# A change to a kernel

A Trainium2 kernel in raw Bass. Each change is traced through the code before it is run; then its result is given, and at the end why.

## The inputs

From the reference program:

~~~python
kernel_name = 'mk_seq_postln_d1_jaxref_r4_740e70'
_drawn_inputs = setup_inputs
def setup_inputs(seed: int=0):
    np.random.seed(seed)
    _w = jnp.asarray
    def _L0_attn_setup():
        import jax, jax.numpy as jnp
        import numpy as np
        import math
        N, S, E, H = (4, 1024, 256, 16)
        D = E // H
        key = jax.random.key(seed)
        ks = jax.random.split(key, 9)
        w = 1.0 / math.sqrt(E)
        mk = lambda k, shape: jax.random.normal(k, shape, jnp.float32) * w
        return {'x': jax.random.normal(ks[0], (N, S, E), jnp.float32), 'Wq': mk(ks[1], (E, E)), 'bq': mk(ks[2], (E,)), 'Wk': mk(ks[3], (E, E)), 'bk': mk(ks[4], (E,)), 'Wv': mk(ks[5], (E, E)), 'bv': mk(ks[6], (E,)), 'Wo': mk(ks[7], (E, E)), 'bo': mk(ks[8], (E,))}
    _L0_attn_in = _L0_attn_setup()
    def _L0_ffn_setup():
        import jax, jax.numpy as jnp
        import numpy as np
        DIM = 256
        def _reference_tuple_inner(x, W_r, W_k, W_v, mu_r, mu_k):
            B, T, C = x.shape
            x_prev = jnp.concatenate([jnp.zeros((B, 1, C), x.dtype), x[:, :-1, :]], axis=1)
            xr = mu_r * x + (1.0 - mu_r) * x_prev
            xk = mu_k * x + (1.0 - mu_k) * x_prev
            r = jax.nn.sigmoid(jnp.einsum('btc,dc->btd', xr, W_r))
            k = jnp.einsum('btc,dc->btd', xk, W_k)
            k_act = jnp.square(jax.nn.relu(k))
            out = r * jnp.einsum('btc,dc->btd', k_act, W_v)
            new_state = x[:, -1, :]
            return (out, new_state)
        key = jax.random.key(seed)
        ks = jax.random.split(key, 6)
        B, T, C = (8, 512, DIM)
        x = jax.random.normal(ks[0], (B, T, C), dtype=jnp.float32)
        s = 1.0 / np.sqrt(C)
        W_r = jax.random.uniform(ks[1], (C, C), jnp.float32, -s, s)
        W_k = jax.random.uniform(ks[2], (C, C), jnp.float32, -s, s)
        W_v = jax.random.uniform(ks[3], (C, C), jnp.float32, -s, s)
        mu_r = jax.random.uniform(ks[4], (C,), jnp.float32)
        mu_k = jax.random.uniform(ks[5], (C,), jnp.float32)
        return {'x': x, 'W_r': W_r, 'W_k': W_k, 'W_v': W_v, 'mu_r': mu_r, 'mu_k': mu_k}
    _L0_ffn_in = _L0_ffn_setup()
    _d = {'L0_attn_x': _L0_attn_in['x'], 'L0_attn_Wq': _L0_attn_in['Wq'], 'L0_attn_bq': _L0_attn_in['bq'], 'L0_attn_Wk': _L0_attn_in['Wk'], 'L0_attn_bk': _L0_attn_in['bk'], 'L0_attn_Wv': _L0_attn_in['Wv'], 'L0_attn_bv': _L0_attn_in['bv'], 'L0_attn_Wo': _L0_attn_in['Wo'], 'L0_attn_bo': _L0_attn_in['bo'], 'L0_ffn_W_r': _L0_ffn_in['W_r'], 'L0_ffn_W_k': _L0_ffn_in['W_k'], 'L0_ffn_W_v': _L0_ffn_in['W_v'], 'L0_ffn_mu_r': _L0_ffn_in['mu_r'], 'L0_ffn_mu_k': _L0_ffn_in['mu_k']}
    _x0 = _d['L0_attn_x']
    _d['L0_attn_x'] = jax.random.normal(jax.random.fold_in(jax.random.key(seed), 1), (4, 2048, 256), dtype=_x0.dtype)
    del _x0
    return _d
def setup_inputs(seed=0):
    import zlib
    import numpy as np
    out = dict(_drawn_inputs(seed))
    spreads = {}
    factors = {'L0_attn_bq': 3.104, 'L0_attn_bk': 3.17, 'L0_ffn_W_r': 3.186, 'L0_ffn_mu_r': 6.419}
    for name, (base, spread) in spreads.items():
        noise = np.random.default_rng([zlib.crc32(name.encode()), seed]).standard_normal(out[name].shape)
        drawn = base * np.exp(spread * noise) if base else spread * noise
        out[name] = jnp.asarray(drawn.astype(out[name].dtype))
    for name, factor in factors.items():
        out[name] = (out[name] * factor).astype(out[name].dtype)
    return out
~~~

## The kernel

This version passes the check below. Parts that the changes do not touch are left out, as marked.

~~~python
from contextlib import ExitStack
import concourse.bass as bass
from concourse import mybir
ALU = mybir.AluOpType
ACT = mybir.ActivationFunctionType
AX = mybir.AxisListType
F32, BF16 = mybir.dt.float32, mybir.dt.bfloat16
ds = bass.ds
P = 128
BATCH, SEQ, E, HEADS = 4, 2048, 256, 16
D = E // HEADS
ECH = E // P
SLICE = 2 * P
SLICES = BATCH * SEQ // SLICE
LAG = SEQ // SLICE
TOK = P // HEADS
GROUPS = SLICE // TOK
OCT = 8
OCTS = GROUPS // OCT
BLOCKS = 6
Q_BLOCKS = ((0, 3), (1, 2), (2, 1))
PARTS_K = BLOCKS * D
# ... lines 23 to 26 left out
DMA = 16
def build(nc, x_tok, x_t, wqk_t, wv_t, wo_t, wr_t, wkk_t, wvv_t, b_qk, bv, bo, mu_r, mu_k, out):
    parts_dram = nc.dram_tensor("parts_dram", [SLICES, 2, 3, E, SLICE], BF16).ap()
    v_dram = nc.dram_tensor("v_dram", [SLICES, HEADS, SLICE, D], F32).ap()
    heads_out = nc.dram_tensor("heads_out", [BATCH + 1, HEADS, SEQ, D], F32).ap()
    with ExitStack() as ctx:
        def sb(name, shape, dt=F32):
            return ctx.enter_context(nc.sbuf_tensor(name, shape, dt))
        def ps(name, banks=1):
            return ctx.enter_context(nc.psum_tensor(name, [P, 512 * banks], F32))
        def sem(name):
            return ctx.enter_context(nc.semaphore(name))
# ... lines 39 to 44 left out
        ident = sb("ident", [P, P])
# ... lines 46 to 48 left out
        credit = sb("credit", [P, 9])
        xt = [sb(f"xt{i}", [P, ECH, SLICE]) for i in range(2)]
        full = [sb(f"full{j}", [P, ECH, SLICE]) for j in range(2)]
        rest = [sb(f"rest{j}", [P, ECH, SLICE]) for j in range(2)]
        parts = sb("parts", [P, 2, 3, ECH, SLICE], BF16)
# ... lines 54 to 65 stand in the diff
        attn_t = sb("attn_t", [P, ECH, SLICE])
        xrow = sb("xrow", [P, 2, E])
        xb = sb("xb", [P, 2, E])
        z = sb("z", [P, 2, E])
        stats = sb("stats", [P, 2, 6])
# ... lines 71 to 77 stand in the diff
        xr = sb("xr", [P, ECH, SLICE])
        xk = sb("xk", [P, ECH, SLICE])
        gate_tanh = sb("gate_tanh", [P, 2, E])
        k_relu = sb("k_relu", [P, ECH, SLICE])
        k_act = sb("k_act", [P, ECH, SLICE])
        gated = sb("gated", [P, 2, E])
        z2 = sb("z2", [P, 2, E])
        stats2 = sb("stats2", [P, 2, 6])
        mean_var2 = sb("mean_var2", [P, 2, 2])
        var_eps2 = sb("var_eps2", [P, 2])
        rstd2 = sb("rstd2", [P, 2])
        y = sb("y", [P, 2, E])
        s_ps = [ps(f"s_ps{i}", 2) for i in range(2)]
        pv_ps = ps("pv_ps")
        bank_a, bank_b, bank_c = ps("bank_a"), ps("bank_b"), ps("bank_c")
        consts_loaded, zeroed, scaled, tables = sem("consts_loaded"), sem("zeroed"), sem("scaled"), sem("tables")
        x_loaded = [sem(f"x_loaded{i}") for i in range(2)]
        q_ready, q_taken, k_ready, k_taken = sem("q_ready"), sem("q_taken"), sem("k_ready"), sem("k_taken")
        v_ready, v_taken = sem("v_ready"), sem("v_taken")
        hi_done, rest_done, mid_done, lo_done = sem("hi_done"), sem("rest_done"), sem("mid_done"), sem("lo_done")
        parts_stored, v_stored = sem("parts_stored"), sem("v_stored")
        qk_loaded = [sem(f"qk_loaded{i}") for i in range(2)]
        v_loaded = [sem(f"v_loaded{i}") for i in range(2)]
# ... lines 101 to 128 stand in the diff
        def _(sp):
            def load_x(a, i):
                sp.dma_start(xt[i][:, :, :], x_t.rearrange("(c p) n -> p c n", p=P)[:, :, ds(a * SLICE, SLICE)]
                             ).then_inc(x_loaded[i], DMA)
            def store_v(a):
                sp.wait_ge(v_taken, a + 1)
                for t in range(2):
                    sp.dma_start(v_dram[a][:, t * P:(t + 1) * P, :].rearrange("h p d -> p h d"),
                                 v_sb[:, t, :].rearrange("p (h d) -> p h d", d=D)).then_inc(v_stored, DMA)
            def store_parts(a):
                sp.wait_ge(lo_done, 2 * a + 2)
                sp.dma_start(parts_dram[a].rearrange("j r (c p) n -> p (j r c) n", p=P),
                             parts[:, :, :, :, :].rearrange("p j r c n -> p (j r c) n")).then_inc(parts_stored, DMA)
            def load_qkv(a, i):
# ... lines 143 to 153 stand in the diff
            def load_finish(c):
                rows = heads_out[c >> 3].rearrange("h s d -> (h s d)").rearrange("(r f) -> r f", f=E)
                sp.dma_start(yrow[:, :, :], rows[ds((c & 7) * SLICE, SLICE), :].rearrange("(t p) f -> p t f", p=P)
                             ).then_inc(y_loaded, DMA)
                if not (isinstance(c, int) and c == 0):
                    sp.wait_ge(xb_ready, c)
                sp.dma_start(xrow[:, :, :], x_tok[ds(c * SLICE, SLICE), :].rearrange("(t p) f -> p t f", p=P)
                             ).then_inc(x_rows_loaded, DMA)
            def store_y(c):
                sp.wait_ge(y_ready, 2 * (c + 1))
                sp.dma_start(out[ds(c * SLICE, SLICE), :].rearrange("(t p) f -> p t f", p=P), y[:, :, :]
                             ).then_inc(y_stored, DMA)
# ... lines 166 to 173 left out
            load_x(1, 1)
            for a in range(2):
                store_v(a)
                store_parts(a)
                load_qkv(a, a)
# ... lines 179 to 221 stand in the diff
        def _(pe):
            def rows_by(dst, lhs, name, ready):
                for i in range(2):
                    for c in range(ECH):
                        mm = nc.tensor.matmul(dst[:, i * E:(i + 1) * E], lhs[:, c, i * P:(i + 1) * P], w[name][:, c, :],
                                              start=(c == 0), stop=(c == ECH - 1))
                mm.then_inc(ready, 1)
            def columns_by(dst, rhs, name, first, ready):
                for f in range(ECH):
                    for c in range(ECH):
                        mm = nc.tensor.matmul(dst[:, f * SLICE:(f + 1) * SLICE],
                                              w[name][:, c, first + f * P:first + (f + 1) * P], rhs[:, c, 0:SLICE],
                                              start=(c == 0), stop=(c == ECH - 1))
                mm.then_inc(ready, 1)
            def to_columns(dst, src, ready):
                for ch in range(ECH):
                    for t in range(2):
                        mm = nc.tensor.transpose(dst[:, ch * SLICE + t * P:ch * SLICE + (t + 1) * P],
                                                 src[:, t, ch * P:(ch + 1) * P], ident[:, :])
                mm.then_inc(ready, 1)
            def group_of(t, i, gr):
                return t[i][:, :, :].rearrange("p h (t g) -> p (h t) g", g=GROUPS)[:, :, gr]
            def score_rows(i, o):
                for j in range(OCT):
                    gr = o * OCT + j
                    mm = nc.tensor.matmul(s_ps[o % 2][:, j * P:(j + 1) * P], group_of(qp, i, gr), group_of(kp, i, gr),
                                          start=True, stop=True)
                mm.then_inc(rows_ready, 1)
            def score_columns(i, o):
                for j in range(OCT):
                    gr = o * OCT + j
                    dst = s_ps[o % 2][:, j * P:(j + 1) * P]
# ... lines 254 to 268 stand in the diff
                for o in which:
                    if o >= 2:
                        pe.wait_ge(max_done, OCTS * a + o - 1)
                    score_rows(i, o)
            pe.wait_ge(consts_loaded, N_CONST_DMAS * DMA)
            pe.wait_ge(scaled, 3)
            for a in range(2):
# ... lines 276 to 279 left out
                if a:
                    pe.wait_ge(q_taken, 2)
                columns_by(bank_a, xt[a], "wqk", 0, q_ready)
                if a:
                    pe.wait_ge(k_taken, 2)
                columns_by(bank_b, xt[a], "wqk", E, k_ready)
# ... lines 286 to 364 stand in the diff
                return ((g >> 1) + 1) * DMA
# ... lines 366 to 386 stand in the diff
                act.wait_ge(ready, a + 1)
                act.wait_ge(rest_done, 2 * a + j + 1)
                for ch in range(ECH):
                    nc.scalar.activation(full[j][:, ch, :], src[:, ch * SLICE:(ch + 1) * SLICE], ACT.Identity,
                                         bias=b_col[:, j * ECH + ch:j * ECH + ch + 1]).then_inc(taken, 1)
                act.wait_ge(parts_stored, (a + 1) * DMA)
                act.wait_ge(taken, 2 * (a + 1))
                nc.scalar.activation(parts[:, j, 0, :, :], full[j][:, :, :], ACT.Copy).then_inc(hi_done, 1)
            def middle(a, j):
                act.wait_ge(rest_done, 2 * a + j + 3)
# ... lines 397 to 403 stand in the diff
            def take_x1_t(c):
                act.wait_ge(xt_ready, c + 1)
                act.wait_ge(carry_ready, c + 1)
                nc.scalar.activation(x1_t[:, :, 1:1 + SLICE], bank_a[:, :].rearrange("p (c n) -> p c n", c=ECH), ACT.Copy
                                     ).then_inc(xt_taken, 1)
# ... lines 409 to 414 stand in the diff
            act.wait_ge(scaled, 3)
            for a in range(2):
                take_projection(a, 0, bank_a, q_ready, q_taken)
# ... lines 418 to 452 stand in the diff
                dve.wait_ge(v_ready, a + 1)
                dve.wait_ge(v_stored, (a + 1) * 2 * DMA)
                bias = bv_row[:, :].rearrange("p (o f) -> p o f", o=1).broadcast_to([P, 2, E])
                nc.vector.tensor_tensor(v_sb[:, :, :], bank_c[:, :].rearrange("p (t f) -> p t f", t=2), bias, ALU.add
                                        ).then_inc(v_taken, 1)
# ... lines 458 to 461 left out
            def lows(a, j):
                dve.wait_ge(mid_done, 2 * a + j + 1)
                nc.vector.tensor_tensor(parts[:, j, 2, :, :], rest[j][:, :, :], parts[:, j, 1, :, :], ALU.subtract
                                        ).then_inc(lo_done, 1)
            def maxes(a, which):
                for o in which:
                    dve.wait_ge(rows_ready, OCTS * a + o + 1)
                    nc.vector.tensor_reduce(maxima[:, o * OCT:(o + 1) * OCT],
                                            s_ps[o % 2][:, :].rearrange("p (g n) -> p g n", g=OCT), AX.X, ALU.max
                                            ).then_inc(max_done, 1)
            def max_split(a):
                dve.wait_ge(max_done, OCTS * (a + 1))
                nc.vector.tensor_copy(max_parts[:, 0, :], maxima[:, :]).then_inc(maxp_step, 1)
                dve.wait_ge(maxp_step, 4 * a + 1)
                nc.vector.tensor_tensor(max_rest[:, :], maxima[:, :], max_parts[:, 0, :], ALU.subtract).then_inc(maxp_step, 1)
                dve.wait_ge(maxp_step, 4 * a + 2)
                nc.vector.tensor_copy(max_parts[:, 1, :], max_rest[:, :]).then_inc(maxp_step, 1)
# ... lines 479 to 492 stand in the diff
                    nc.vector.bn_stats(stats_t[:, t, :], src[:, t, :]).then_inc(step, 1)
                dve.wait_ge(step, c * 5 + 2)
                nc.vector.memset(ve[:, :], 0.0)
                for t in range(2):
                    nc.vector.bn_aggr(mv[:, t, :], stats_t[:, t, :]).then_inc(step, 1)
                dve.wait_ge(step, c * 5 + 4)
                nc.vector.tensor_scalar(ve[:, :], mv[:, :, 1], EPS, None, ALU.add).then_inc(step, 1)
            def take_o(c):
# ... lines 501 to 504 left out
                moments(z, stats, mean_var, var_eps, ln1_step, c)
            def normalise(src, mv, rs, dst, rstd_ready, ready, c):
                dve.wait_ge(rstd_ready, c + 1)
                for t in range(2):
                    nc.vector.tensor_scalar(dst[:, t, :], src[:, t, :], mv[:, t, 0:1], rs[:, t:t + 1],
# ... lines 510 to 527 stand in the diff
                dve.wait_ge(y_stored, (c + 1) * DMA)
                normalise(z2, mean_var2, rstd2, y, ln2_rstd, y_ready, c)
            for t in (ident, ident_h):
                nc.vector.memset(t[:, :], 0.0).then_inc(zeroed, 1)
            nc.vector.memset(select[:, :, :], 0.0).then_inc(zeroed, 1)
# ... lines 533 to 539 stand in the diff
            nc.vector.tensor_scalar(b_col[:, 0:ECH], b_col[:, 0:ECH], SCALE, None, ALU.mult).then_inc(scaled, 1)
            for a in range(2):
                take_v(a)
                for j in range(2):
                    rests(a, j)
                for j in range(2):
# ... lines 546 to 584 stand in the diff
                pool.wait_ge(x_rows_loaded, (c + 1) * DMA)
                pool.wait_ge(z_ready, c + 1)
                bias = bo_row[:, :].rearrange("p (o f) -> p o f", o=1).broadcast_to([P, 2, E])
                nc.gpsimd.tensor_tensor(xb[:, :, :], xrow[:, :, :], bias, ALU.add).then_inc(xb_ready, 1)
            def carry_in(c):
                nc.gpsimd.tensor_copy(x1_t[:, :, 0:1], carry[:, :, ds(c & 7, 1)]).then_inc(carry_ready, 1)
            def rsqrt(dst, src, step, ready, c):
                pool.wait_ge(step, (c + 1) * 5)
                nc.gpsimd.tensor_tensor(dst[:, :], src[:, :], minus_half[:, :], ALU.pow).then_inc(ready, 1)
            def differ(c):
# ... lines 595 to 606 stand in the diff
            nc.gpsimd.memset(carry[:, :, :], 0.0).then_inc(tables, 1)
            pool.wait_ge(zeroed, 9)
            tables_done = 1
            for t in (ident, ident_h):
# ... lines 611 to 620 left out
            for i in range(2):
                for t, fill in ((qp, 0.0), (kp, 1.0)):
                    rows = t[i][PARTS_K:ROWS, :, :].rearrange("r h (t g) -> r h t g", t=TOK)
                    pool.wait_ge(tables, tables_done)
                    nc.gpsimd.affine_select(out=rows, in_=rows, compare_op=ALU.not_equal, fill=fill, base=0,
                                            pattern=[[0, HEADS], [-1, TOK], [0, GROUPS]], channel_multiplier=1
# ... lines 627 to 639 stand in the diff
    import concourse.bacc as bacc
    from concourse.bass_utils import run_bass_kernel_spmd
    def by_width(a):
        return a.reshape(HEADS, D, -1).swapaxes(0, 1).reshape(a.shape)
    x = np.ascontiguousarray(L0_attn_x).reshape(BATCH * SEQ, E)
# ... lines 645 to 660 left out
~~~

## The check

Each version is built for the chip and then run in the instruction-level simulator with its race detector on. The run must end, and the outputs must be finite and agree with the reference within bounds. A version can fail by a data race, a semaphore race, a deadlock, NaN or inf, wrong values, a read of memory that it has not written, or a refusal by the build. The simulator fills memory that was never written with NaN and refuses most reads of bytes that still belong to an earlier tile.

## Change 1, to the kernel above

~~~diff
--- before.py
+++ after.py
@@ -54,12 +54,13 @@
         v_sb = sb("v_sb", [P, 2, E])
         qp = [sb(f"qp{i}", [ROWS, HEADS, SLICE], BF16) for i in range(2)]
         kp = [sb(f"kp{i}", [ROWS, HEADS, SLICE], BF16) for i in range(2)]
-        vp = [sb(f"vp{i}", [P, GROUPS, D + 1]) for i in range(2)]
+        vp = [sb(f"vp{i}", [P, GROUPS, 2 * D]) for i in range(2)]
         maxima = sb("maxima", [P, GROUPS])
         max_rest = sb("max_rest", [P, GROUPS])
         max_parts = sb("max_parts", [P, 3, GROUPS], BF16)
         max_t = sb("max_t", [PARTS_K, P], BF16)
         probs = [sb(f"probs{o}", [P, OCT, P]) for o in range(OCTS)]
+        weighed_t = sb("weighed_t", [P, 2, P])
         inv_sum = sb("inv_sum", [P, GROUPS])
         attn = sb("attn", [P, GROUPS, D])
         yrow = sb("yrow", [P, 2, E])
@@ -71,7 +72,7 @@
         mean_var = sb("mean_var", [P, 2, 2])
         var_eps = sb("var_eps", [P, 2])
         rstd = sb("rstd", [P, 2])
-        x1 = sb("x1", [P, 2, E])
+        x1 = [sb(f"x1_{i}", [P, 2, E]) for i in range(2)]
         x1_t = sb("x1_t", [P, ECH, 1 + SLICE])
         carry = sb("carry", [P, ECH, LAG + 1])
         diff = sb("diff", [P, ECH, SLICE])
@@ -101,28 +102,36 @@
         rows_ready, max_done, maxp_step = sem("rows_ready"), sem("max_done"), sem("maxp_step")
         mt_ready, mt_taken = sem("mt_ready"), sem("mt_taken")
         cols_ready, exp_done, pv_ready = sem("cols_ready"), sem("exp_done"), sem("pv_ready")
+        weighed, weighed_taken = sem("weighed"), sem("weighed_taken")
         inv_done, attn_done, attn_stored = sem("inv_done"), sem("attn_done"), [sem(f"attn_stored{h}") for h in range(2)]
         y_loaded, x_rows_loaded, xb_ready = sem("y_loaded"), sem("x_rows_loaded"), sem("xb_ready")
         yt_ready, yt_taken, o_ready, z_ready = sem("yt_ready"), sem("yt_taken"), sem("o_ready"), sem("z_ready")
         ln1_step, ln1_rstd, x1_ready = sem("ln1_step"), sem("ln1_rstd"), sem("x1_ready")
-        xt_ready, xt_taken, carry_ready = sem("xt_ready"), sem("xt_taken"), sem("carry_ready")
+        xt_ready, xt_taken = sem("xt_ready"), sem("xt_taken")
+        carry_ready, carry_saved = sem("carry_ready"), sem("carry_saved")
         diff_ready, mix_ready = sem("diff_ready"), sem("mix_ready")
         r_ready, r_taken, kk_ready, kk_taken = sem("r_ready"), sem("r_taken"), sem("kk_ready"), sem("kk_taken")
         kact_ready, vv_ready, vv_taken, z2_ready = sem("kact_ready"), sem("vv_ready"), sem("vv_taken"), sem("z2_ready")
         ln2_step, ln2_rstd, y_ready, y_stored = sem("ln2_step"), sem("ln2_rstd"), sem("y_ready"), sem("y_stored")
         N_CONST_DMAS = 6 + 2 + 3
-        N_LOAD_DMAS = 6
+        N_LOAD_DMAS = 3 + BLOCKS
         N_TABLES = 10
         block = ctx.enter_context(nc.Block())
         def loops(engine, body):
             with engine.Fori(0, LAG // 2) as m:
                 for i in range(2):
-                    body(2 * m + i, i, True, True, False)
-            with engine.Fori(LAG // 2, SLICES // 2 - 1) as m:
+                    body(2 * m + i, i, True, True, False, False)
+            body(LAG, 0, True, True, True, False)
+            body(LAG + 1, 1, True, True, True, True)
+            with engine.Fori(LAG // 2 + 1, SLICES // 2 - 1) as m:
                 for i in range(2):
-                    body(2 * m + i, i, True, True, True)
-            body(SLICES - 2, 0, False, True, True)
-            body(SLICES - 1, 1, False, False, True)
+                    body(2 * m + i, i, True, True, True, True)
+            body(SLICES - 2, 0, False, True, True, True)
+            body(SLICES - 1, 1, False, False, True, True)
+        def last_slices(engine, body):
+            with engine.Fori((SLICES - LAG) // 2, SLICES // 2) as m:
+                for i in range(2):
+                    body(2 * m + i, i)
         def flat(t):
             return t[:, :, :].rearrange("p a b -> p (a b)")
         @block.sync
@@ -143,11 +152,12 @@
                 sp.wait_ge(parts_stored, (a + 2) * DMA)
                 row = 0
                 for part, n in Q_BLOCKS:
-                    q = parts_dram[a, 0, part].rearrange("(o d h) n -> o d (h n)", o=1, d=D).broadcast_to([n, D, HEADS * SLICE])
-                    k = parts_dram[a, 1, 0:n].rearrange("r (d h) n -> (r d) (h n)", d=D)
-                    for dst, src in ((qp, q), (kp, k)):
-                        sp.dma_start(dst[i][row:row + n * D, :, :].rearrange("p h n -> p (h n)"), src).then_inc(qk_loaded[i], DMA)
-                    row += n * D
+                    sp.dma_start(kp[i][row:row + n * D, :, :].rearrange("p h n -> p (h n)"),
+                                 parts_dram[a, 1, 0:n].rearrange("r (d h) n -> (r d) (h n)", d=D)).then_inc(qk_loaded[i], DMA)
+                    for _ in range(n):
+                        sp.dma_start(qp[i][row:row + D, :, :].rearrange("p h n -> p (h n)"),
+                                     parts_dram[a, 0, part].rearrange("(d h) n -> d (h n)", d=D)).then_inc(qk_loaded[i], DMA)
+                        row += D
                 sp.wait_ge(v_stored, (a + 2) * 2 * DMA)
                 sp.dma_start(vp[i][:, :, 0:D], v_dram[a].rearrange("h (t g) d -> (h t) g d", t=TOK)
                              ).then_inc(v_loaded[i], DMA)
@@ -179,43 +189,44 @@
                 if a == 0:
                     sp.wait_ge(k_ready, 1)
                     load_x(2, 0)
-            def body(g, i, ahead, scored, finishes):
+            def body(g, i, ahead, scored, begins, ends):
                 if ahead:
                     store_v(g + 2)
                     load_x((g + 3) & (SLICES - 1), 1 - i)
                 for half in range(2):
-                    sp.wait_ge(attn_done, 2 * g + half + 2)
+                    sp.wait_ge(attn_done, OCTS * g + 2 * half + 3)
                     cols = slice(half * GROUPS // 2, (half + 1) * GROUPS // 2)
                     dst = heads_out[g >> 3, :, ds((g & 7) * SLICE, SLICE), :].rearrange("h (t g) d -> h t g d", t=TOK)
                     sp.dma_start(dst[:, :, cols, :].rearrange("h t g d -> h t (g d)"), attn[:, cols, :]
                                  ).then_inc(attn_stored[half], DMA)
-                if finishes:
+                if begins:
                     for half in range(2):
                         sp.wait_ge(attn_stored[half], (g + 2) * DMA)
                     load_finish(g - LAG + 1)
+                if ends:
+                    store_y(g - LAG - 1)
                 if ahead:
                     store_parts(g + 2)
-                    sp.wait_ge(pv_ready, 2 * (g + 2))
+                    sp.wait_ge(weighed, OCTS * (g + 2))
                     load_qkv(g + 2, i)
-                if finishes:
-                    store_y(g - LAG)
-            def between():
-                for half in range(2):
-                    sp.wait_ge(attn_stored[half], (LAG + 1) * DMA)
-                load_finish(0)
             with sp.Fori(0, LAG // 2) as m:
                 for i in range(2):
-                    body(2 * m + i, i, True, True, False)
-            between()
-            with sp.Fori(LAG // 2, SLICES // 2 - 1) as m:
+                    body(2 * m + i, i, True, True, False, False)
+            for half in range(2):
+                sp.wait_ge(attn_stored[half], (LAG + 1) * DMA)
+            load_finish(0)
+            body(LAG, 0, True, True, True, False)
+            body(LAG + 1, 1, True, True, True, True)
+            with sp.Fori(LAG // 2 + 1, SLICES // 2 - 1) as m:
                 for i in range(2):
-                    body(2 * m + i, i, True, True, True)
-            body(SLICES - 2, 0, False, True, True)
-            body(SLICES - 1, 1, False, False, True)
+                    body(2 * m + i, i, True, True, True, True)
+            body(SLICES - 2, 0, False, True, True, True)
+            body(SLICES - 1, 1, False, False, True, True)
             with sp.Fori(SLICES - LAG, SLICES - 1) as c:
                 sp.wait_ge(yt_ready, c + 1)
                 load_finish(c + 1)
-                store_y(c)
+                store_y(c - 1)
+            store_y(SLICES - 2)
             store_y(SLICES - 1)
             sp.wait_ge(y_stored, DMA * (SLICES + 1))
         @block.tensor
@@ -254,15 +265,22 @@
                     nc.tensor.matmul(dst, group_of(kp, i, gr), group_of(qp, i, gr), start=True, stop=False)
                     mm = nc.tensor.matmul(dst, select[:, gr, :], max_t[:, :], start=False, stop=True)
                 mm.then_inc(cols_ready, 1)
-            def weigh(i, o):
-                for j in range(OCT):
-                    at = (o % 2) * OCT + j
-                    mm = nc.tensor.matmul(pv_ps[:, at * (D + 1):(at + 1) * (D + 1)], probs[o][:, j, :],
-                                          vp[i][:, o * OCT + j, :], start=True, stop=True)
-                if o % 2:
-                    mm.then_inc(pv_ready, 1)
+            def weigh(g, i, o):
+                pe.wait_ge(exp_done, OCTS * g + o + 1)
+                pe.wait_ge(attn_done, OCTS * g + o + 1)
+                for n in range(OCT // 4):
+                    for j in range(4):
+                        mm = nc.tensor.matmul(pv_ps[j * 2 * D:(j + 1) * 2 * D, n * P:(n + 1) * P],
+                                              vp[i][:, o * OCT + n * 4 + j, :], probs[o][:, n * 4 + j, :],
+                                              start=True, stop=True)
+                mm.then_inc(weighed, 1)
+            def turn_weighed(g, o):
+                pe.wait_ge(weighed_taken, OCTS * g + o + 1)
+                for n in range(OCT // 4):
+                    mm = nc.tensor.transpose(pv_ps[:, 2 * P + n * P:2 * P + (n + 1) * P], weighed_t[:, n, :], ident[:, :])
+                mm.then_inc(pv_ready, 1)
             def turn_maxima(ready):
-                mm = nc.tensor.matmul(bank_b[0:PARTS_K, 0:P], max_parts[:, :, :].rearrange("p r g -> p (r g)"),
+                mm = nc.tensor.matmul(bank_c[0:PARTS_K, 0:P], max_parts[:, :, :].rearrange("p r g -> p (r g)"),
                                       ident_h[:, :], start=True, stop=True)
                 mm.then_inc(ready, 1)
             def score_all_rows(a, i, which):
@@ -286,79 +304,93 @@
             pe.wait_ge(tables, N_TABLES)
             pe.wait_ge(qk_loaded[0], N_LOAD_DMAS * DMA)
             score_all_rows(0, 0, range(OCTS))
-            pe.wait_ge(maxp_step, 4)
-            pe.wait_ge(k_taken, 4)
-            turn_maxima(mt_ready)
-            def body(g, i, ahead, scored, finishes):
+            def key(c, with_q):
+                pe.wait_ge(mix_ready, 4 * c + 4)
+                if with_q is not None:
+                    pe.wait_ge(q_taken, with_q)
+                columns_by(bank_a, xk, "wkk", 0, kk_ready)
+            def receptance(c, with_k):
+                if with_k is not None:
+                    pe.wait_ge(k_taken, with_k)
+                rows_by(bank_b, xr, "wr", r_ready)
+            def turn_y(c):
+                pe.wait_ge(y_loaded, (c + 1) * DMA)
+                to_columns(bank_a, yrow, yt_ready)
+            def project_o(c):
+                pe.wait_ge(yt_taken, c + 1)
+                rows_by(bank_b, attn_t, "wo", o_ready)
+            def value(c):
+                pe.wait_ge(kact_ready, c + 1)
+                rows_by(bank_c, k_act, "wvv", vv_ready)
+            def turn_x1(c, i):
+                pe.wait_ge(x1_ready, 2 * (c + 1))
+                to_columns(bank_a, x1[i], xt_ready)
+            def body(g, i, ahead, scored, begins, ends):
                 c = g - LAG
-                if finishes:
-                    pe.wait_ge(y_loaded, (c + 1) * DMA)
-                    pe.wait_ge(kk_taken, c + 1)
-                    pe.wait_ge(q_taken, 2 * (g + 2) if ahead else 2 * SLICES)
-                    to_columns(bank_a, yrow, yt_ready)
-                if ahead:
-                    pe.wait_ge(x_loaded[i], x_count(g, i))
-                    pe.wait_ge(v_taken, g + 2)
-                    if finishes:
-                        pe.wait_ge(vv_taken, c + 1)
-                    rows_by(bank_c, xt[i], "wv", v_ready)
+                projected = g + 2 if ahead else SLICES
+                if ends:
+                    key(c - 1, 2 * projected)
+                    pe.wait_ge(vv_taken, c)
+                pe.wait_ge(maxp_step, 4 * (g + 1))
+                pe.wait_ge(v_taken, projected)
+                turn_maxima(mt_ready)
+                if ends:
+                    receptance(c - 1, 2 * projected)
+                if begins:
+                    if ends:
+                        pe.wait_ge(kk_taken, c + 1)
+                    else:
+                        pe.wait_ge(q_taken, 2 * projected)
+                    turn_y(c)
                 pe.wait_ge(mt_taken, g + 1)
                 for o in range(2):
                     pe.wait_ge(max_done, OCTS * g + o + 3)
                     score_columns(i, o)
-                if finishes:
-                    pe.wait_ge(yt_taken, c + 1)
-                    rows_by(bank_b, attn_t, "wo", o_ready)
-                pe.wait_ge(exp_done, OCTS * g + 1)
+                pe.wait_ge(v_loaded[i], v_count(g, i))
+                weigh(g, i, 0)
+                if ahead:
+                    pe.wait_ge(x_loaded[i], x_count(g, i))
+                    rows_by(bank_c, xt[i], "wv", v_ready)
                 score_columns(i, 2)
-                pe.wait_ge(v_loaded[i], v_count(g, i))
-                pe.wait_ge(attn_done, 2 * g + 1)
-                weigh(i, 0)
-                pe.wait_ge(exp_done, OCTS * g + 2)
+                turn_weighed(g, 0)
+                if begins:
+                    if ends:
+                        pe.wait_ge(r_taken, c)
+                    else:
+                        pe.wait_ge(k_taken, 2 * projected)
+                    project_o(c)
+                weigh(g, i, 1)
                 score_columns(i, 3)
-                weigh(i, 1)
-                if ahead:
-                    pe.wait_ge(q_taken, 2 * (g + 2))
-                    if finishes:
-                        pe.wait_ge(yt_taken, c + 1)
+                turn_weighed(g, 1)
+                if ends:
+                    if ahead:
+                        pe.wait_ge(v_taken, g + 3)
+                    value(c - 1)
+                weigh(g, i, 2)
+                if begins:
+                    turn_x1(c, i)
+                turn_weighed(g, 2)
+                if ahead:
+                    if begins:
+                        pe.wait_ge(xt_taken, c + 1)
+                    else:
+                        pe.wait_ge(q_taken, 2 * projected)
                     columns_by(bank_a, xt[i], "wqk", 0, q_ready)
-                    if finishes:
-                        pe.wait_ge(z_ready, c + 2)
-                    columns_by(bank_b, xt[i], "wqk", E, k_ready)
-                pe.wait_ge(attn_done, 2 * g + 2)
-                pe.wait_ge(exp_done, OCTS * g + 3)
-                weigh(i, 2)
-                pe.wait_ge(exp_done, OCTS * g + 4)
-                weigh(i, 3)
-                if finishes:
-                    pe.wait_ge(x1_ready, 2 * (c + 1))
-                    if ahead:
-                        pe.wait_ge(q_taken, 2 * (g + 3))
-                    to_columns(bank_a, x1, xt_ready)
+                weigh(g, i, 3)
                 if scored:
                     pe.wait_ge(qk_loaded[1 - i], qk_count(g, i))
-                    score_all_rows(g + 1, 1 - i, range(0, 2))
-                if finishes:
-                    pe.wait_ge(mix_ready, 4 * c + 4)
-                    if ahead:
-                        pe.wait_ge(k_taken, 2 * (g + 3))
-                    rows_by(bank_b, xr, "wr", r_ready)
-                    columns_by(bank_a, xk, "wkk", 0, kk_ready)
+                    score_all_rows(g + 1, 1 - i, range(0, 1))
+                turn_weighed(g, 3)
+                if scored:
+                    score_all_rows(g + 1, 1 - i, range(1, 2))
+                if ahead:
+                    if begins:
+                        pe.wait_ge(z_ready, c + 2)
+                    else:
+                        pe.wait_ge(k_taken, 2 * projected)
+                    columns_by(bank_b, xt[i], "wqk", E, k_ready)
                 if scored:
                     score_all_rows(g + 1, 1 - i, range(2, OCTS))
-                    pe.wait_ge(maxp_step, 4 * (g + 2))
-                    if finishes:
-                        pe.wait_ge(r_taken, c + 1)
-                    else:
-                        pe.wait_ge(k_taken, 2 * (g + 3))
-                    turn_maxima(mt_ready)
-                if finishes:
-                    pe.wait_ge(kact_ready, c + 1)
-                    if ahead:
-                        pe.wait_ge(v_taken, g + 3)
-                    else:
-                        pe.wait_ge(vv_taken, c + 1)
-                    rows_by(bank_c, k_act, "wvv", vv_ready)
             def x_count(g, i):
                 return ((g >> 1) + 2) * DMA
             def v_count(g, i):
@@ -366,21 +398,21 @@
             def qk_count(g, i):
                 return ((g + 1 >> 1) + 1) * DMA * N_LOAD_DMAS
             loops(pe, body)
-            with pe.Fori(SLICES - LAG, SLICES) as c:
-                pe.wait_ge(y_loaded, (c + 1) * DMA)
+            def last(c, i):
+                key(c - 1, None)
+                receptance(c - 1, None)
                 pe.wait_ge(kk_taken, c + 1)
-                to_columns(bank_a, yrow, yt_ready)
+                turn_y(c)
                 pe.wait_ge(r_taken, c)
-                pe.wait_ge(yt_taken, c + 1)
-                rows_by(bank_b, attn_t, "wo", o_ready)
-                pe.wait_ge(x1_ready, 2 * (c + 1))
-                to_columns(bank_a, x1, xt_ready)
-                pe.wait_ge(mix_ready, 4 * c + 4)
-                columns_by(bank_a, xk, "wkk", 0, kk_ready)
-                rows_by(bank_b, xr, "wr", r_ready)
-                pe.wait_ge(kact_ready, c + 1)
-                pe.wait_ge(vv_taken, c + 1)
-                rows_by(bank_c, k_act, "wvv", vv_ready)
+                project_o(c)
+                pe.wait_ge(vv_taken, c)
+                value(c - 1)
+                turn_x1(c, i)
+            last_slices(pe, last)
+            key(SLICES - 1, None)
+            receptance(SLICES - 1, None)
+            pe.wait_ge(vv_taken, SLICES)
+            value(SLICES - 1)
         @block.scalar
         def _(act):
             def take_projection(a, j, src, ready, taken):
@@ -397,7 +429,7 @@
                 nc.scalar.activation(parts[:, j, 1, :, :], rest[j][:, :, :], ACT.Copy).then_inc(mid_done, 1)
             def take_maxima(a):
                 act.wait_ge(mt_ready, a + 1)
-                nc.scalar.activation(max_t[:, :], bank_b[0:PARTS_K, 0:P], ACT.Copy).then_inc(mt_taken, 1)
+                nc.scalar.activation(max_t[:, :], bank_c[0:PARTS_K, 0:P], ACT.Copy).then_inc(mt_taken, 1)
             def take_yt(c):
                 act.wait_ge(yt_ready, c + 1)
                 nc.scalar.activation(flat(attn_t), bank_a[:, :], ACT.Copy).then_inc(yt_taken, 1)
@@ -409,6 +441,13 @@
             def take_r(c):
                 act.wait_ge(r_ready, c + 1)
                 nc.scalar.activation(flat(gate_tanh), bank_b[:, :], ACT.Tanh, scale=0.5).then_inc(r_taken, 1)
+            def exp(g, o):
+                act.wait_ge(cols_ready, OCTS * g + o + 1)
+                act.wait_ge(weighed, OCTS * g + o + 1)
+                nc.scalar.activation(flat(probs[o]), s_ps[o % 2][:, :], ACT.Exp).then_inc(exp_done, 1)
+            def take_weighed(g, o):
+                act.wait_ge(weighed, OCTS * g + o + 1 + OCTS)
+                nc.scalar.activation(flat(weighed_t), pv_ps[:, 0:2 * P], ACT.Copy).then_inc(weighed_taken, 1)
             def take_kk(c):
                 act.wait_ge(kk_ready, c + 1)
                 nc.scalar.activation(flat(k_relu), bank_a[:, :], ACT.Relu).then_inc(kk_taken, 1)
@@ -418,35 +457,39 @@
                 take_projection(a, 1, bank_b, k_ready, k_taken)
                 middle(a, 0)
                 middle(a, 1)
-            take_maxima(0)
-            def body(g, i, ahead, scored, finishes):
+            def body(g, i, ahead, scored, begins, ends):
                 c = g - LAG
-                if finishes:
+                if ends:
+                    take_kk(c - 1)
+                take_maxima(g)
+                if ends:
+                    take_r(c - 1)
+                if begins:
                     take_yt(c)
-                for o in range(OCTS):
-                    act.wait_ge(cols_ready, OCTS * g + o + 1)
-                    if o % 2 == 0:
-                        act.wait_ge(pv_ready, 2 * g + o // 2 + 1)
-                    nc.scalar.activation(flat(probs[o]), s_ps[o % 2][:, :], ACT.Exp).then_inc(exp_done, 1)
+                exp(g, 0)
+                exp(g, 1)
+                take_weighed(g, 0)
+                exp(g, 2)
+                take_weighed(g, 1)
+                exp(g, 3)
+                take_weighed(g, 2)
+                if begins:
+                    take_x1_t(c)
+                take_weighed(g, 3)
                 if ahead:
                     take_projection(g + 2, 0, bank_a, q_ready, q_taken)
+                    middle(g + 2, 0)
                     take_projection(g + 2, 1, bank_b, k_ready, k_taken)
-                if finishes:
-                    take_x1_t(c)
-                if ahead:
-                    middle(g + 2, 0)
                     middle(g + 2, 1)
-                if finishes:
-                    take_r(c)
-                    take_kk(c)
-                if scored:
-                    take_maxima(g + 1)
             loops(act, body)
-            with act.Fori(SLICES - LAG, SLICES) as c:
+            def last(c, i):
+                take_kk(c - 1)
+                take_r(c - 1)
                 take_yt(c)
                 take_x1_t(c)
-                take_kk(c)
-                take_r(c)
+            last_slices(act, last)
+            take_kk(SLICES - 1)
+            take_r(SLICES - 1)
         @block.vector
         def _(dve):
             def take_v(a):
@@ -479,14 +522,15 @@
                 dve.wait_ge(maxp_step, 4 * a + 3)
                 nc.vector.tensor_tensor(max_parts[:, 2, :], max_rest[:, :], max_parts[:, 1, :], ALU.subtract
                                         ).then_inc(maxp_step, 1)
-            def take_attention(g, half):
-                cols = slice(half * GROUPS // 2, (half + 1) * GROUPS // 2)
-                pv = pv_ps[:, 0:GROUPS // 2 * (D + 1)].rearrange("p (g e) -> p g e", e=D + 1)
-                dve.wait_ge(pv_ready, 2 * g + half + 3)
+            def take_attention(g, o):
+                cols = slice(o * OCT, (o + 1) * OCT)
+                pv = pv_ps[:, 2 * P:4 * P].rearrange("p (g e) -> p g e", e=2 * D)
+                dve.wait_ge(pv_ready, OCTS * g + o + 1)
                 nc.vector.reciprocal(inv_sum[:, cols], pv[:, :, D]).then_inc(inv_done, 1)
-                dve.wait_ge(attn_stored[half], (g + 1) * DMA)
-                dve.wait_ge(inv_done, 2 * g + half + 1)
-                inv = inv_sum[:, cols].rearrange("p (g o) -> p g o", o=1).broadcast_to([P, GROUPS // 2, D])
+                if o % 2 == 0:
+                    dve.wait_ge(attn_stored[o // 2], (g + 1) * DMA)
+                dve.wait_ge(inv_done, OCTS * g + o + 1)
+                inv = inv_sum[:, cols].rearrange("p (g o) -> p g o", o=1).broadcast_to([P, OCT, D])
                 nc.vector.tensor_tensor(attn[:, cols, :], pv[:, :, 0:D], inv, ALU.mult).then_inc(attn_done, 1)
             def moments(src, stats_t, mv, ve, step, c):
                 for t in range(2):
@@ -510,18 +554,18 @@
                                             ALU.subtract, ALU.mult).then_inc(ready, 1)
             def mix(c):
                 dve.wait_ge(diff_ready, c + 1)
-                for i, dst in enumerate((xr, xk)):
+                for i, dst in ((1, xk), (0, xr)):
                     for ch in range(ECH):
                         nc.vector.scalar_tensor_tensor(out=dst[:, ch, :], in0=diff[:, ch, :], scalar=mu[:, i, ch:ch + 1],
                                                        in1=x1_t[:, ch, 0:SLICE], op0=ALU.mult, op1=ALU.add
                                                        ).then_inc(mix_ready, 1)
-            def take_vv(c):
+            def take_vv(c, i):
                 dve.wait_ge(vv_ready, c + 1)
                 dve.wait_ge(r_taken, c + 1)
                 nc.vector.scalar_tensor_tensor(out=flat(gated), in0=flat(gate_tanh), scalar=1.0, in1=bank_c[:, :],
                                                op0=ALU.add, op1=ALU.mult).then_inc(vv_taken, 1)
                 dve.wait_ge(vv_taken, c + 2)
-                nc.vector.tensor_tensor(z2[:, :, :], gated[:, :, :], x1[:, :, :], ALU.add).then_inc(z2_ready, 1)
+                nc.vector.tensor_tensor(z2[:, :, :], gated[:, :, :], x1[i][:, :, :], ALU.add).then_inc(z2_ready, 1)
                 dve.wait_ge(z2_ready, c + 1)
                 moments(z2, stats2, mean_var2, var_eps2, ln2_step, c)
             def result(c):
@@ -533,7 +577,7 @@
             for i in range(2):
                 nc.vector.memset(qp[i][PARTS_K:ROWS, :, :], MASK).then_inc(zeroed, 1)
                 nc.vector.memset(kp[i][PARTS_K:ROWS, :, :], 0.0).then_inc(zeroed, 1)
-                nc.vector.memset(vp[i][:, :, D:D + 1], 1.0).then_inc(zeroed, 1)
+                nc.vector.memset(vp[i][:, :, D:2 * D], 1.0).then_inc(zeroed, 1)
             dve.wait_ge(consts_loaded, N_CONST_DMAS * DMA)
             nc.vector.tensor_scalar(w["wvv"][:, :, :], w["wvv"][:, :, :], 0.5, None, ALU.mult).then_inc(scaled, 1)
             nc.vector.tensor_scalar(w["wqk"][:, :, 0:E], w["wqk"][:, :, 0:E], SCALE, None, ALU.mult).then_inc(scaled, 1)
@@ -546,39 +590,48 @@
                     lows(a, j)
             maxes(0, range(OCTS))
             max_split(0)
-            def body(g, i, ahead, scored, finishes):
+            def body(g, i, ahead, scored, begins, ends):
                 c = g - LAG
                 if ahead:
                     take_v(g + 2)
-                if finishes:
+                take_attention(g, 0)
+                if begins:
                     take_o(c)
-                take_attention(g, 0)
-                if finishes:
-                    normalise(z, mean_var, rstd, x1, ln1_rstd, x1_ready, c)
+                take_attention(g, 1)
+                if begins:
+                    normalise(z, mean_var, rstd, x1[i], ln1_rstd, x1_ready, c)
+                if ends:
+                    take_vv(c - 1, 1 - i)
+                take_attention(g, 2)
+                take_attention(g, 3)
+                if scored:
+                    maxes(g + 1, range(0, 1))
                 if ahead:
                     rests(g + 2, 0)
+                if scored:
+                    maxes(g + 1, range(1, 2))
+                if begins:
+                    mix(c)
+                if ahead:
                     rests(g + 2, 1)
-                take_attention(g, 1)
-                if scored:
-                    maxes(g + 1, range(0, 2))
-                if finishes:
-                    mix(c)
-                if ahead:
-                    lows(g + 2, 0)
-                    lows(g + 2, 1)
                 if scored:
                     maxes(g + 1, range(2, OCTS))
                     max_split(g + 1)
-                if finishes:
-                    take_vv(c)
-                    result(c)
+                if ahead:
+                    lows(g + 2, 0)
+                    lows(g + 2, 1)
+                if ends:
+                    result(c - 1)
             loops(dve, body)
-            with dve.Fori(SLICES - LAG, SLICES) as c:
+            def last(c, i):
                 take_o(c)
-                normalise(z, mean_var, rstd, x1, ln1_rstd, x1_ready, c)
+                normalise(z, mean_var, rstd, x1[i], ln1_rstd, x1_ready, c)
+                take_vv(c - 1, 1 - i)
                 mix(c)
-                take_vv(c)
-                result(c)
+                result(c - 1)
+            last_slices(dve, last)
+            take_vv(SLICES - 1, 1)
+            result(SLICES - 1)
         @block.gpsimd
         def _(pool):
             def add_bias(c):
@@ -595,12 +648,13 @@
                 pool.wait_ge(xt_taken, c + 1)
                 nc.gpsimd.tensor_tensor(diff[:, :, :], x1_t[:, :, 1:1 + SLICE], x1_t[:, :, 0:SLICE], ALU.subtract
                                         ).then_inc(diff_ready, 1)
-                nc.gpsimd.tensor_copy(carry[:, :, ds((c & 7) + 1, 1)], x1_t[:, :, SLICE:SLICE + 1])
+                nc.gpsimd.tensor_copy(carry[:, :, ds((c & 7) + 1, 1)], x1_t[:, :, SLICE:SLICE + 1]
+                                      ).then_inc(carry_saved, 1)
             def square(c):
                 pool.wait_ge(kk_taken, c + 2)
                 nc.gpsimd.tensor_tensor(k_act[:, :, :], k_relu[:, :, :], k_relu[:, :, :], ALU.mult).then_inc(kact_ready, 1)
             for n, (s, by) in enumerate(((z_ready, 1), (y_stored, DMA), (attn_done, 1), (attn_stored[0], DMA), (attn_stored[1], DMA),
-                                         (rest_done, 2), (vv_taken, 1), (kk_taken, 1), (pv_ready, 2))):
+                                         (rest_done, 2), (vv_taken, 1), (kk_taken, 1), (weighed, OCTS))):
                 nc.gpsimd.memset(credit[:, n:n + 1], 0.0).then_inc(s, by)
             nc.gpsimd.memset(minus_half[:, 0:1], -0.5).then_inc(parts_stored, DMA)
             nc.gpsimd.memset(minus_half[:, 1:2], -0.5).then_inc(v_stored, 2 * DMA)
@@ -627,13 +681,20 @@
                                             ).then_inc(tables, 1)
                     tables_done += 1
             pool.wait_ge(tables, tables_done)
-            with pool.Fori(0, SLICES) as c:
+            add_bias(0)
+            carry_in(0)
+            rsqrt(rstd, var_eps, ln1_step, ln1_rstd, 0)
+            differ(0)
+            with pool.Fori(1, SLICES) as c:
+                square(c - 1)
+                pool.wait_ge(carry_saved, c)
                 add_bias(c)
                 carry_in(c)
                 rsqrt(rstd, var_eps, ln1_step, ln1_rstd, c)
                 differ(c)
-                square(c)
-                rsqrt(rstd2, var_eps2, ln2_step, ln2_rstd, c)
+                rsqrt(rstd2, var_eps2, ln2_step, ln2_rstd, c - 1)
+            square(SLICES - 1)
+            rsqrt(rstd2, var_eps2, ln2_step, ln2_rstd, SLICES - 1)
 def kernel(L0_attn_x, L0_attn_Wq, L0_attn_bq, L0_attn_Wk, L0_attn_bk, L0_attn_Wv, L0_attn_bv, L0_attn_Wo, L0_attn_bo,
            L0_ffn_W_r, L0_ffn_W_k, L0_ffn_W_v, L0_ffn_mu_r, L0_ffn_mu_k):
     import numpy as np
~~~

### Trace

1. The diff in order:
- SBUF: `vp` becomes [P, 32, 32], new `weighed_t`, and `x1` becomes two tiles.
- Semaphores: `weighed`, `weighed_taken`, `carry_saved`; `N_LOAD_DMAS` = 3 + BLOCKS.
- `loops` splits `finishes` into `begins`/`ends` and unrolls slices 8 and 9; `last_slices` is new.
- SP: split q loads, `attn_done` counts per octet, the `weighed` gate, `store_y` one slice later.
- PE: `weigh` gives V^T·probs in four PSUM quadrants, `turn_weighed` is new, `turn_maxima` moves to `bank_c`, the FFN lags a slice.
- ACT: `exp`, `take_weighed`, new order. DVE: `take_attention` per octet, `mix` order, `x1[i]`. Pool: rotated loop, credit on `weighed`.

2. Shapes. GROUPS = 32, OCT = 8, OCTS = 4, SLICES = 32, LAG = 8. `weigh` has lhsT [128 keys, 32], rhs [128 keys, 128 queries] and output partitions 32j..32j+31, columns n*128 on. The Trainium skill (TensorE) allows column tiles starting at 0/32/64/96. Each `start=True` clears bits only, over its bank and quadrant, and nothing accumulates there. Rows 0..15 are the weighted V and rows 16..31 the sum of probabilities. The fp32 transpose puts group n*4+j, element e at column 256 + (n*4+j)*32 + e, which `"p (g e) -> p g e", e=2 * D` reads; column D is a sum. All 128 rows of `weighed_t` are written. `vp[..., D:2*D]` is set to 1.0 and the DMA fills 0:D.

3. Is `pv_ps`, one bank used by three engines, ever shared? `weigh(g,o)` waits `attn_done` ≥ 4g+o+1; with the credit of 1 that is `take_attention` through octet o-1. ACT waits `weighed` ≥ 4g+o+5, which is the credit of 4 plus this octet. PE turns after `weighed_taken` ≥ 4g+o+1, and DVE reads after `pv_ready` ≥ 4g+o+1, whose credit was removed. For g=0, o=0 the values are 1, 5, 1, 1. PE writes nothing else to that bank between turn and weigh. `weighed_t` is rewritten only after the next weigh, hence after the turn. Closed.

4. `probs[o]`: `exp` waits `weighed` ≥ 4g+o+1, so weigh(g-1,o) has finished. s_ps[0] is rewritten by `score_columns(i, 2)` after weigh 0 waited for exp 0; s_ps[1] by columns 3 after weigh 1 waited for exp 1. Rows of g+1 follow weigh 3, hence exp 3. No overlap.

5. Loads. Q_BLOCKS gives 3 k DMAs and 6 q DMAs, 9 in all; `row` grows by D inside the copies and k uses it beforehand. The gate `weighed` ≥ 4(g+2) means every weigh of slice g is done, and all earlier PE reads with it, since matmuls complete in program order per the Trainium skill (TensorE). Each half store waits 4g+3 and 4g+5, octets 1 and 3 including the credit. On DVE the even octet's `attn_stored` wait covers both octets of its half.

6. `bank_c`: maxima(g), then V(g+2), then value(c-1). `turn_maxima` waits `v_taken` ≥ `projected` (g+2, but 32 at g=31) and, if `ends`, `vv_taken` ≥ c: credit plus take_vv 0..c-2. V follows `mt_taken` g+1; value follows `v_taken` g+3. At g=30, 31 value follows `mt_taken`. `max_parts` is rewritten only after rows of g+1, which PE issues after the turn.

7. `bank_a`: key(c-1), y(c), x1(c), q(g+2). The guards are q_taken 2(g+2) (64 at g=31), kk_taken c+1, yt_taken c+1 (inside `project_o`) and xt_taken c+1. At g=31 the previous body projected nothing, so x1(22) was last; mix_ready 4c in `key` implies diff(22), hence xt_taken. `bank_b`: receptance after k_taken, project_o after r_taken ≥ c, k after z_ready ≥ c+2. At g=31 mix(22) follows take_o(22) on DVE.

8. Can `receptance(c - 1, None)` in `last`, which has no `vv_taken` wait before it, let ACT overwrite `gate_tanh` under take_vv(c-2)? `key` first waits mix_ready 4c. DVE runs take_vv(c-2) before mix(c-1), and take_vv itself waits `vv_taken` on its first operation. For c=24 this is take_vv(22) in body 31, then mix(23). The wait in `key` closes it.

9. Pool rotation. Does `carry_in(c)` overwrite x1_t column 0 while mix(c-1) reads it? `square(c-1)` precedes it and waits kk_taken c+1, hence key(c-1), hence mix(c-1). The saved carry is waited for with `carry_saved` ≥ c, since column (c&7) was written by differ(c-1); this also covers ACT's next write, through `carry_ready`. `differ(c)` waits xt_taken c+1, after turn_x1(c), after key(c-1), so diff is free. k_relu and k_act: take_vv(c-2), which needed square and value of c-2, precedes mix(c-1).

10. `x1[i]`: c and g have equal parity as LAG = 8. normalise(c) writes x1[c%2], and take_vv(c-1, 1-i) reads the other. The old reader turn_x1(c-2) is closed by the rsqrt(c) chain: Pool already passed differ(c-1). The tail's take_vv(31, 1) has the right parity.

11. Deadlock, g=9, c=1. PE: key(0), turn_maxima, receptance(0), turn_y(1), columns 0 and 1, weigh 0, V, columns 2, turn 0, project_o, weigh 1, columns 3, turn 1, value(0), weigh 2, turn_x1, turn 2, q, weigh 3, rows 0, turn 3, rows 1, k, remaining rows. ACT takes kk(0), maxima, r(0), yt(1), exp 0 and 1, weighed 0, exp 2, weighed 1, exp 3, weighed 2, x1_t, weighed 3, q, middle 0, k, middle 1. DVE: take_v(11), attn 0, take_o, attn 1, normalise, take_vv(0), attn 2 and 3, maxes 0, rests 0, maxes 1, mix, rests 1, maxes 2 and 3, max_split, lows 0 and 1, result(0). Each wait looks back in this combined order. middle 0 needs rests 0, which needs maxes 0, not k. Pool's rsqrt2(0) follows differ(1) and feeds result(0) at DVE's end; SP's store_y(0) then frees store_parts(11), needed one body later.

12. Ends. SP body 31 loads finish 24 and stores y 22; its loop c=24..30 loads 25..31 and stores 23..29; then 30 and 31. The final wait 16*33 includes the credit. PE's tail waits vv_taken 32 = 1+31. Slices 8 and 9 with integer g index as the integer prologue does.

13. The unseen lines of `rests` and `take_o` keep their own waits, and their call order per slice is unchanged (q before k, c rising). Growth is 3840 + 1024 + 2048 bytes per partition; listed tiles come to roughly 115 KiB, far from 208 KiB.

14. No fault was found. The riskiest new access is the shared `pv_ps` bank, closed by `pe.wait_ge(attn_done, OCTS * g + o + 1)`. The remaining risk is a builder objection to the output at partition 96, which the Trainium skill permits. A pass is forecast.

Verdict before the run: it passes the check (chance of passing: 85 in 100).

### Result

The version passed the check.

## Why change 1 passed

A near version failed with a data race:

~~~text
PsumBankConflict: PSUM bank conflict (core 0): DVE READ(pv_ps) and the earlier PE WRITE(pv_ps) both use PSUM bank 4, partitions 0-31, and nothing orders them: the earlier instruction is PE instruction #124 and engine DVE is only synchronized with PE instructions through #119.
Prior Instruction I-891 :  PE Matmult out=[dt.float32@pv_ps_set+128:[[512, 32], [1, 128]]] in=[dt.float32@probs1_set+512:[[1024, 128], [1, 128]], dt.float32@vp0_set+384:[[1024, 128], [1, 32]]] start_tensor_calc=True stop_tensor_calc=True tile_size=(128, 32) tile_position=(0, 0) 
[cut]
~~~

From that version to this one (the hunks that bear on the fault; 5 others are left out):

~~~diff
--- before.py
+++ after.py
@@ -268,4 +268,5 @@
             def weigh(g, i, o):
                 pe.wait_ge(exp_done, OCTS * g + o + 1)
+                pe.wait_ge(attn_done, OCTS * g + o + 1)
                 for n in range(OCT // 4):
                     for j in range(4):
@@ -276,5 +277,4 @@
             def turn_weighed(g, o):
                 pe.wait_ge(weighed_taken, OCTS * g + o + 1)
-                pe.wait_ge(attn_done, OCTS * g + o + 1)
                 for n in range(OCT // 4):
                     mm = nc.tensor.transpose(pv_ps[:, 2 * P + n * P:2 * P + (n + 1) * P], weighed_t[:, n, :], ident[:, :])
~~~

The riskiest place is `pv_ps`, a single bank shared by three engines: PE writes weighed sums to columns 0 to 255 and transposes to columns 256 to 511, ACT reads the first half, DVE the second. The columns are disjoint, but the PSUM page says a bank must be guarded by bank and quadrant, not by address.

The line that keeps it right is `pe.wait_ge(attn_done, OCTS * g + o + 1)` inside `weigh`. With the credit of 1 from Pool, it holds PE until DVE's `take_attention` of the previous octet has finished reading. In the near version this wait stood in `turn_weighed`, so the next octet's `weigh` could write columns 0 to 255 while DVE still read columns 256 to 511 of the previous octet.

The message shows exactly that: a DVE read of `pv_ps` against a PE matmult from `probs1` and `vp0`, output at offset 128, bank 4, partitions 0-31, `tile_position=(0, 0)`. That is octet 1, n=1, j=0 of `weigh`. DVE was synchronized with PE only through #119, while the write is #124. Likely the read is `take_attention` of octet 0; the message does not name its octet. The 5 left-out hunks are not printed; the moved wait supplies the missing edge.

The rule comes from the PSUM page and the message.

On a chip. No chip run of this version is shown, and a pass in the simulator leaves that open.

The trace in hindsight. The forecast was right. Step 3 decided it: it asked whether the one bank is ever shared and closed it with the `attn_done` wait in `weigh`, the line the near version lacked there. Step 10 holds: differ(c-1) waits `xt_taken` ≥ c, which shows turn_x1(c-1), issued after turn_x1(c-2). Step 9 is too broad in "column (c&7) was written by differ(c-1)": for c = 8, 16 and 24, differ(c-1) writes column 8, and column 0 keeps the zero of Pool's memset; its conclusion stands. Step 13 rests on left-out lines of `rests` and `take_o`. The result settles step 14's doubt about outputs starting at partition 96.

To carry over. When several engines use different columns of one PSUM bank, check that each write waits for the other engines' reads of the whole bank and quadrant, above all when a wait moves between two instructions that write it.
